# A change to a kernel

A Trainium2 kernel in raw Bass. Each change is traced through the code before it is run; then its result is given, and at the end why.

## The kernel

This version passes the check below. Parts that the changes do not touch are left out, as marked.

~~~python
from contextlib import ExitStack
import numpy as np
import concourse.bass as bass
from concourse import mybir
ALU = mybir.AluOpType
ACT = mybir.ActivationFunctionType
AX = mybir.AxisListType
F32 = mybir.dt.float32
I32 = mybir.dt.int32
F16 = mybir.dt.float16
BF16 = mybir.dt.bfloat16
U8 = mybir.dt.uint8
P = 128
# ... lines 14 to 16 left out
def ceil_div(a, b):
    return -(-a // b)
class Order:
    def __init__(self, sem):
        self.sem, self.n = sem, 0
    def of(self, made):
        made.then_inc(self.sem, 1)
        self.n += 1
        return made
def build_gnn_moe(nc, x, src, dst, W, att_src, att_dst, bias, gamma, beta,
                  Wr, br, ln_g, ln_b, W1, b1, W2, b2, out):
    N, D = x.shape
    HEADS, DH = att_src.shape
    E = src.shape[0]
    NE, _, HID = W1.shape
    KD = D // P
    KH = HID // P
    NT = ceil_div(N, P)
    LAST = N - (NT - 1) * P
# ... lines 36 to 42 left out
    ROW = D + HEADS
    PICK = 2 * HEADS
    TOP = 2
    SAFE_RANGE = 60.0
    FAR_BELOW = -1e38
    FT = (N * TOP - NE) // P + NE
# ... lines 49 to 52 left out
    XROW = D + 4
    W_COL, FIRST_COL = D, D + 2
    X_SCALE = 2.0 ** 11
    node_table = nc.dram_tensor("node_table", (N, ROW), F32, kind="Internal").ap()
    src_pad = nc.dram_tensor("src_pad", (SLOTS_UP, P), I32, kind="Internal").ap()
    dst_pad = nc.dram_tensor("dst_pad", (SLOTS_UP, P), I32, kind="Internal").ap()
# ... lines 59 to 64 stand in the diff
            return ctx.enter_context(nc.semaphore(name))
# ... lines 66 to 69 left out
            def take(self, name, shape, dt=F32):
                t = nc.alloc_sbuf_tensor_at(name, list(shape), dt, offset=self.at)
                self.at += ceil_div(int(np.prod(shape[1:])) * (1 if dt == U8 else 2 if dt in (F16, BF16) else 4), 32) * 32
                assert self.at <= nc.sbuf_usable_end, name
                return t
        small = Region(base)
        ident = small.take("ident", [P, P])
        part = small.take("part", [P, 1])
        eps = small.take("eps", [P, 1])
# ... lines 79 to 82 left out
        iota_free = small.take("iota_free", [P, P])
        ones = small.take("ones", [P, P])
# ... lines 85 to 90 stand in the diff
        vecs = small.take("vecs", [P, VECS])
        expert_cols = small.take("expert_cols", [P, NE, COLS])
# ... lines 93 to 99 left out
        scale = small.take("scale", [P, 3, NE], I32)
# ... lines 101 to 103 left out
        acc = region_acc.take("acc", [P, NT + 1, ROW])
        XR, CR, HR = 8, 4, 3
        PW = 2 * P
# ... lines 107 to 129 left out
        pick_parts = early.take("pick_parts", [P, NT + 1, 3, PICK], BF16)
# ... lines 131 to 134 left out
        GB = 4
# ... lines 136 to 152 left out
        s1w = Region(region_acc.at)
# ... lines 154 to 160 stand in the diff
        own = s1w.take("own", [P, NT, HEADS])
        own2 = s1w.take("own2", [P, NT, HEADS])
# ... lines 163 to 169 left out
        m_row = s1w.take("m_row", [P, 2, P], I32)
        m_row_f = s1w.take("m_row_f", [P, 2, P])
# ... lines 172 to 181 stand in the diff
        m_out = s1w.take("m_out", [P, HEADS])
        m_table = s1w.take("m_table", [P, NT, HEADS])
# ... lines 184 to 192 left out
        NG = 7
        assert NT % NG == 0
        GROUPS = NT // NG
        RB = 5
        BLOCKS = ceil_div(GROUPS, 2)
        s3 = Region(region_w1.at)
# ... lines 199 to 212 stand in the diff
            s3.take(n, [P, NT]) for n in ("mean", "var", "sd1", "v2", "sd2", "gain", "shift"))
        assert s3.at <= w2_end
        tail = Region(w2_end)
        b2_all = Region(w2_end).take("b2_all", [P, NE, D])
        prob = tail.take("prob", [P, NT, NE])
# ... lines 218 to 222 left out
        same = tail.take("same", [P, NE, NT])
        iota_lane = tail.take("iota_lane", [P, P, NG], F16)
        iota_tile = tail.take("iota_tile", [P, FT, NG], F16)
        list_off = tail.take("list_off", [P, BLOCKS, FT])
        meta = tail.take("meta", [P, NT, XROW - D])
# ... lines 228 to 232 left out
        rs1 = tail.take("rs1", [P, NT])
# ... lines 234 to 242 left out
        bank = [ctx.enter_context(nc.psum_tensor(f"bank{i}", [P, 512], F32)) for i in range(8)]
# ... lines 244 to 246 left out
        vector_order = Order(sem("vector_order"))
        edges_padded, last_loaded = sem("edge_lists_padded"), sem("last_dst_loaded")
# ... lines 249 to 255 stand in the diff
        x_stats, x_sd, xn_made = sem("x_stats"), sem("x_sd"), sem("xn_made")
        x_turned, xnT_copied, rows_done, rows_kept = (
            sem(n) for n in ("x_turned", "xnT_copied", "rows_done", "rows_kept"))
# ... lines 259 to 267 left out
        slots_based, vecs_turned, vecs_kept = sem("slots_based"), sem("vecs_turned"), sem("vecs_kept")
# ... lines 269 to 276 stand in the diff
        LISTS_AT = 9
        HALF_SLOTS = SLOTS_UP // 2
        def rows_of(n):
            return LAST if n == NT - 1 else P
# ... lines 281 to 306 left out
        def sync_stage1(e):
# ... lines 308 to 336 left out
            e.dma_start(last_dst[:, :].rearrange("p (c a) -> p c a", a=1),
                        dst_pad.rearrange("(c p) k -> p c k", p=P)[:, :, P - 1:P],
                        allow_slow_non_contiguous=True).then_inc(last_loaded, 16)
# ... lines 340 to 346 left out
        def scalar_loads(e):
            e.dma_start(w_ext[:, :, 0:D], W.rearrange("(k p) n -> p k n", p=P)).then_inc(w_loaded, 16)
# ... lines 349 to 354 stand in the diff
        def scalar_stage1(e):
            e.wait_ge(vector_const, EPS_MADE)
            for n in range(NT + 4):
                if n < NT:
                    e.wait_ge(x_stats, n + 1)
                    e.activation(rstd[:, n:n + 1], ln_stats[:, n, 1:2], ACT.Sqrt, bias=eps[:, :]).then_inc(x_sd, 1)
# ... lines 361 to 368 left out
                if t >= 0:
# ... lines 370 to 376 stand in the diff
                    e.dma_start(dst_rows[g * P:(g + 1) * P, :], raw_row[:, g, :]).then_inc(rows_written, 16)
            e.wait_ge(pool_const, BLANK)
            e.dma_start(x_rows[N:N + P, :], blank[:, :]).then_inc(blanks_written, 16)
            e.dma_start(out[N:N + P, :], blank[:, 0:D]).then_inc(blanks_written, 16)
# ... lines 381 to 383 left out
            e.activation(acc[:, 0:NT, D:ROW], own[:, :, :], ACT.Exp).then_inc(own_weighed, 1)
# ... lines 385 to 456 left out
        def vector_stage1(e):
            def fold():
                e.wait_ge(w_loaded, W_LOADED)
                for k in range(KD):
                    for i in range(2):
                        vector_order.of(e.tensor_tensor(w_att[:, k, i, :], w_ext[:, k, 0:D], att_rows[:, i, :], ALU.mult))
                e.wait_ge(vector_order.sem, vector_order.n)
# ... lines 464 to 469 stand in the diff
# ... lines 470 to 511 left out
        def vector_starts_acc(e):
            vector_order.of(e.tensor_tensor(own2[:, :, :], a_dst_ap, acc[:, 0:NT, D:ROW], ALU.add))
            e.wait_ge(vector_order.sem, vector_order.n)
            vector_order.of(e.scalar_tensor_tensor(own[:, :, :], own2[:, :, :], NEG_SLOPE, own2[:, :, :],
# ... lines 516 to 529 stand in the diff
            e.wait_ge(own_weighed, 2)
            for g in range(GROUPS):
                rows = acc[:, g * NG:(g + 1) * NG, 0:D].rearrange("p n (h d) -> p n h d", d=DH)
                e.tensor_tensor(rows, rows, own_weights[:, g * NG:(g + 1) * NG, :].rearrange("p n (h a) -> p n h a", a=1)
# ... lines 534 to 541 stand in the diff
# ... lines 542 to 547 left out
                if 0 <= i < SLOTS_KEPT:
# ... lines 549 to 557 left out
                    e.transpose(bank[SLOT_TURN[which]][:, 0:P], raw_f[:, which, :], ident[:, :]).then_inc(slots_turned, 1)
# ... lines 559 to 568 left out
# ... lines 569 to 579 stand in the diff
            e.transpose(bank[6][:, 0:VECS], vec_rows[0:VECS, :], ident[0:VECS, 0:VECS]).then_inc(vecs_turned, 1)
        m_sems = {n: sem("max_" + n) for n in ("table", "free", "loads", "gathered", "turned", "scanned", "back", "ready",
# ... lines 582 to 584 left out
        def general_path(e, body):
            e.wait_ge(bound_known, 2)
            e.wait_ge(table_written, TABLE_WRITTEN)
            e.wait_ge(rows_kept, 2 * NT)
# ... lines 589 to 632 left out
                e.transpose(bank[5][0:HEADS, 0:P], m_rows[:, D:ROW], ident[:, :]).then_inc(m_sems["turned"], 1)
# ... lines 634 to 661 left out
                e.wait_ge(m_sems["turned"], i + 1)
# ... lines 663 to 985 left out
        def scalar_edges(e):
# ... lines 987 to 990 left out
            def make_onehotT(b):
# ... lines 992 to 994 left out
                one_where_zero(onehotT[:, b % 2, :], e.activation(onehotT[:, b % 2, :], dst_row[:, b % 2, :], ACT.Abs,
                                                                  bias=minus_one_up[:, :]), onehotT_made)
# ... lines 997 to 1006 left out
# ... lines 1007 to 1012 stand in the diff
                e.activation(weights(b), zbuf[:, 1, :, :], ACT.Exp).then_inc(weighed, 1)
                e.activation(gather_ring[:, b % GB, :, D:ROW], zbuf[:, 1, :, :], ACT.Exp).then_inc(weighed, 1)
# ... lines 1015 to 1020 left out
        def sync_edges(e):
# ... lines 1022 to 1030 left out
            for b in range(BATCHES + 2):
                sync_w1(e, b)
                sync_w2(e, b)
                if b + 3 < BATCHES:
# ... lines 1035 to 1046 stand in the diff
        ROWS_STORED = sum(STORED[1:])
        def wait_x_again(e, g):
# ... lines 1049 to 1057 stand in the diff
        rows_stored = [sem(f"x_rows_stored{i}") for i in range(2)]
        logits_shifted, exps_made, chosen_made, ranked, totals_done = (
            sem(n) for n in ("logits_shifted", "exps_made", "chosen_made", "ranked", "totals_done"))
        meta_made, meta_stored = sem("meta_made"), sem("meta_stored")
# ... lines 1062 to 1069 stand in the diff
        def wait_edges(e):
# ... lines 1071 to 1073 left out
            e.wait_ge(w1_lo_made, PIECES * NE)
# ... lines 1075 to 1081 stand in the diff
            vector_order.of(made)
            e.wait_ge(vector_order.sem, vector_order.n)
        def vector_columns(e):
            e.wait_ge(vector_order.sem, vector_order.n)
            chain(e, e.scalar_tensor_tensor(h_bound[:, :], w1_top[:, :, 0], float(D), w1_top[:, :, 1], ALU.mult, ALU.add))
            vector_order.of(vector_powers(e, SH, slice(0, NE), h_bound[:, :]))
            e.wait_ge(vector_order.sem, vector_order.n)
            e.wait_ge(w1_scaled, NE)
            e.wait_ge(w2_scaled, NE)
            vector_order.of(e.tensor_single_scalar(expert_cols[:, :, PRE_COL:PRE_COL + 1], across(unscale[:, SW1, :], 1),
                                                   1.0 / X_SCALE, ALU.mult))
            vector_order.of(e.tensor_copy(expert_cols[:, :, HS_COL:HS_COL + 1], across(scale[:, SH, :], 1)))
            vector_order.of(e.tensor_tensor(expert_cols[:, :, Y_COL:Y_COL + 1], across(unscale[:, SH, :], 1),
# ... lines 1095 to 1109 stand in the diff
                n = g * NG + i
# ... lines 1111 to 1180 stand in the diff
                e.iota(ap, pattern, base=base, channel_multiplier=step, allow_small_or_imprecise_dtypes=True
                       ).then_inc(iotas_made, 1)
# ... lines 1183 to 1186 left out
            iota(blank_at[:, :], [[0, 1]], N + 1, 1)
            iota(slot_tile[:, 0:PAIRS_F], [[2, PAIRS_F]], 0, 0)
# ... lines 1189 to 1211 stand in the diff
                e.wait_ge(vector_order.sem, vector_order.n)
            def variances(h):
                t = HALVES[h]
                m0, v0, m1, v1 = (bn6[:, t, i] for i in (1, 2, 4, 5))
                join()
                tt(v2[:, t], m0, m1, ALU.subtract)
                tt(rs1[:, t], v0, v1, ALU.add)
                tt(mean[:, t], m0, m1, ALU.add)
                join()
                vector_order.of(e.scalar_tensor_tensor(v2[:, t], v2[:, t], 0.25, v2[:, t], ALU.mult, ALU.mult))
                vector_order.of(e.tensor_single_scalar(mean[:, t], mean[:, t], -0.5, ALU.mult))
                join()
                e.scalar_tensor_tensor(var[:, t], rs1[:, t], 1.0 / D, v2[:, t], ALU.mult, ALU.add).then_inc(var_made, 1)
            def second(h):
                t = HALVES[h]
                e.wait_ge(sd1_made, h + 1)
                vector_order.of(e.reciprocal(rs1[:, t], sd1[:, t]))
                join()
                tt(v2[:, t], var[:, t], rs1[:, t], ALU.mult)
                join()
                e.tensor_tensor(v2[:, t], v2[:, t], rs1[:, t], ALU.mult).then_inc(var2_made, 1)
            def gains(h):
                t = HALVES[h]
                e.wait_ge(sd2_made, h + 1)
                vector_order.of(e.reciprocal(gain[:, t], sd2[:, t]))
                join()
# ... lines 1238 to 1262 stand in the diff
        def vector_route(e):
            def per_tile(ap):
                return ap.rearrange("p (n a) -> p n a", a=1).broadcast_to([P, NT, NE])
            def per_expert(ap):
                return ap.rearrange("p (a h) -> p a h", a=1).broadcast_to([P, NT, NE])
            def tt(o, a, b, op):
                chain(e, e.tensor_tensor(o, a, b, op))
            def reduce_e(o, a, op):
                chain(e, e.tensor_reduce(o, a, AX.X, op))
            Q = eq[:, 0:NT, :]
# ... lines 1273 to 1281 stand in the diff
            e.wait_ge(exps_made, 1)
            reduce_e(peak, pr, ALU.add)
# ... lines 1284 to 1384 left out
            tt(eq[:, :, :], along(slot_odd[:, :]), slots_of(odd_up), ALU.is_ge)
            reduce_e(slot_e[:, 1, :], eq[:, :, :], ALU.add)
# ... lines 1387 to 1413 stand in the diff
            e.matmul(bank[TOT][:, 0:NT * NE], ones[:, :], by_expert, start=True, stop=True).then_inc(totals_done, 1)
            e.matmul(bank[RANK][:, 0:NT * NE], below[:, :], by_expert, start=True, stop=True).then_inc(ranked, 1)
            for i in range(TOP * GROUPS):
                b, at = divmod(i, 2 * TOP)
                e.wait_ge(hots_made, i + 1)
                for j in range(NG):
                    made = e.matmul(bank[LIST][:, b * FT:(b + 1) * FT], lane_hot[:, i % 2, :, j], tile_hot[:, i % 2, :, j],
                                    start=(at == 0 and j == 0),
# ... lines 1422 to 1434 stand in the diff
                e.activation(sd1[:, t], var[:, t], ACT.Sqrt, bias=eps[:, :]).then_inc(sd1_made, 1)
                e.wait_ge(var2_made, h + 1)
                e.activation(sd2[:, t], v2[:, t], ACT.Sqrt, bias=eps[:, :]).then_inc(sd2_made, 1)
            def rows(g):
                e.wait_ge(gains_made, g // 4 + 1)
                wait_stored(e, g)
                for n in range(g * NG, (g + 1) * NG):
                    made = e.activation(acc[:, n, 0:D], acc[:, n, 0:D], ACT.Identity, bias=shift[:, n:n + 1],
                                        scale=gain[:, n:n + 1])
# ... lines 1444 to 1462 stand in the diff
                        ).then_inc(meta_stored, 16)
            e.dma_start(x_rows[(NT - 1) * P:N, D:XROW], meta[0:LAST, NT - 1, :]).then_inc(meta_stored, 16)
            e.wait_ge(experts_known, 1)
# ... lines 1466 to 1477 stand in the diff
        def sync_stage3(e):
            def store(to, of, g, done):
                n, last = g * NG, (g + 1) * NG - 1
                whole = last + 1 if rows_of(last) == P else last
                e.dma_start(to[n * P:whole * P, 0:D].rearrange("(n p) d -> p n d", p=P), of[:, n:whole, 0:D]
                            ).then_inc(done, 16)
                if whole == last:
                    e.dma_start(to[last * P:N, 0:D], of[0:LAST, last, 0:D]).then_inc(done, 16)
            def load(g):
                n, last = g * NG, (g + 1) * NG - 1
                whole = last + 1 if rows_of(last) == P else last
                e.dma_start(r_ring[:, g % RB, 0:whole - n, :],
                            x[n * P:whole * P, :].rearrange("(n p) d -> p n d", p=P)).then_inc(x_again[g % RB], 16)
# ... lines 1491 to 1510 left out
# ... lines 1511 to 1517 stand in the diff
        out_added = sem("out_added")
        XT, HB, YB = (0, 5), (1, 2, 3, 4), (6, 7)
# ... lines 1520 to 1736 left out
        def _(e):
# ... lines 1738 to 1740 left out
# ... lines 1741 to 1747 stand in the diff
# ... lines 1748 to 1791 left out
~~~

## The check

Each version is built for the chip and then run in the instruction-level simulator with its race detector on. The run must end, and the outputs must be finite and agree with the reference within bounds. A version can fail by a data race, a semaphore race, a deadlock, NaN or inf, wrong values, a read of memory that it has not written, or a refusal by the build. The simulator fills memory that was never written with NaN and refuses most reads of bytes that still belong to an earlier tile.

## Change 1, to the kernel above

~~~diff
--- before.py
+++ after.py
@@ -59,6 +59,7 @@
     dst_rows = nc.dram_tensor("dst_rows", (SLOTS_UP, P), U8, kind="Internal").ap()
     segment_max = nc.dram_tensor("segment_max", ((NT + 1) * P, HEADS), F32, kind="Internal").ap()
     x_rows = nc.dram_tensor("x_rows", (N + P, XROW), F32, kind="Internal").ap()
+    x_logits = nc.dram_tensor("x_logits", (P, NT * NE), F32, kind="Internal").ap()
     w2_split = nc.dram_tensor("w2_split", (NE, P, 2, KH * D), F16, kind="Internal").ap()
     with ExitStack() as ctx:
         def sem(name):
@@ -85,6 +86,7 @@
         minus_one_up = small.take("minus_one_up", [P, 1])
         rstd = small.take("rstd", [P, NT])
         x_shift = small.take("x_shift", [P, NT])
+        wrc = small.take("wrc", [P, KD, NE])
         B1_COL, PRE_COL, HS_COL, Y_COL, COLS = 0, KH, KH + 1, KH + 2, KH + 3
         VECS = NE * (KH + 2 * KD)
         assert VECS <= P
@@ -154,7 +156,10 @@
         xt = s1w.take("xt", [P, x_ring, D])
         xn = s1w.take("xn", [P, x_ring, D])
         xnT = s1w.take("xnT", [P, 2, KD, P])
-        w_ext = s1w.take("w_ext", [P, KD, D + PICK])
+        w_ext = s1w.take("w_ext", [P, KD, D + PICK + NE])
+        wr = s1w.take("wr", [P, KD, NE])
+        x_logit = s1w.take("x_logit", [P, NT, NE])
+        sd_again = s1w.take("sd_again", [P, NT])
         att_rows = s1w.take("att_rows", [P, 2, D])
         w_att = s1w.take("w_att", [P, KD, 2, D])
         st6 = s1w.take("st6", [P, x_ring, 6])
@@ -172,10 +177,10 @@
         m_reset = s1w.take("m_reset", [P, 1 + P])
         spare_row = s1w.take("spare_row", [P, 1])
         blank = s1w.take("blank", [P, XROW])
-        pick = s1w.take("pick", [P, NT, PICK])
+        kept = s1w.take("kept", [P, NT, 3, HEADS])
         ln_stats = s1w.take("ln_stats", [P, NT, 2])
         vec_rows = s1w.take("vec_rows", [P, P])
-        pick_rest = s1w.take("pick_rest", [P, NT, PICK])
+        pick_rest = s1w.take("pick_rest", [P, NT, 2, HEADS])
         m_rows = s1w.take("m_rows", [P, ROW])
         m_scan = s1w.take("m_scan", [P, P])
         m_carry = s1w.take("m_carry", [P, 1])
@@ -199,14 +204,23 @@
         r_ring = s3.take("r_ring", [P, RB, NG, D])
         EARLY_W2 = NE // 2
         assert EARLY_W2 * 2 * KH * D * 2 <= s3.at - region_w1.at
-        square = s3.take("square", [P, 2, NG, D])
-        col = s3.take("col", [P, 6, D])
-        bias_row, gamma_row, mean_row, scale_row, sd_row, beta_row = (col[:, i, :] for i in range(6))
-        FR = 4
-        xT = s3.take("xT", [P, FR, KD, P])
+        CHUNK, ACROSS = 4, D + NE
+        CHUNKS = ceil_div(NT, CHUNK)
+        WHOLE = CHUNKS - 1
+        assert NT == WHOLE * CHUNK + 1
+        feat = s3.take("feat", [P, KD, CHUNKS, 6])
+        agg = s3.take("agg", [P, 2, KD, 2])
+        bn_cols = s3.take("bn_cols", [P, 12, KD])
+        bias_col, gamma_col, beta_col, gap_col, mean_col, var_col, sd_col, scale_col, shift_col, rest_col, back_col, gap2_col = (
+            bn_cols[:, i, :] for i in range(12))
+        unit = s3.take("unit", [P, KD, ACROSS])
+        scaled_unit = s3.take("scaled_unit", [P, KD, ACROSS])
+        shifted_unit = s3.take("shifted_unit", [P, KD, ACROSS])
+        shift_rest = s3.take("shift_rest", [P, ACROSS])
+        shift_parts = s3.take("shift_parts", [P, ACROSS], BF16)
+        part_rows = s3.take("part_rows", [P, P], BF16)
+        logits = s3.take("logits", [P, NT, NE])
         bn6 = s3.take("bn6", [P, NT, 6])
-        wr = s3.take("wr", [P, KD, NE])
-        wrc = s3.take("wrc", [P, KD, NE])
         tok = s3.take("tok", [P, NT])
         tok_in_block = s3.take("tok_in_block", [P, 2 * BLOCKS * NG])
         mean, var, sd1, v2, sd2, gain, shift = (
@@ -249,7 +263,7 @@
         FULL = (ET - 1) * P
         EDGES_PADDED = 16 * (8 if E - FULL < P else 6)
         w_loaded, vec_loaded, blanks_written = sem("stage1_weights"), sem("vectors_loaded"), sem("blanks_written")
-        W_LOADED, VEC_LOADED, BLANKS_WRITTEN = 16 * 3, 16 * 3, 16 * 2
+        W_LOADED, VEC_LOADED, BLANKS_WRITTEN = 16 * 4, 16 * 3, 16 * 2
         w_folded = sem("w_folded")
         x_loaded = [sem(f"x_loaded{i}") for i in range(x_ring // 2)]
         table_written = sem("node_table_written")
@@ -269,8 +283,10 @@
         ends_found, all_max_made, bound_known = sem("ends_found"), sem("all_max_made"), sem("bound_known")
         pick_split, rows_clamped, rows_written = sem("pick_split"), sem("dst_rows_clamped"), sem("dst_rows_written")
         shift_made, own_weighed, acc_started = sem("shift_made"), sem("own_weighed"), sem("acc_started")
-        shift_ap = pick[:, 0:NT, HEADS:PICK]
-        a_dst_ap = pick[:, 0:NT, 0:HEADS]
+        assert NE == HEADS
+        a_dst_ap, lx_ap, shift_ap = (kept[:, :, i, :] for i in range(3))
+        pick_ap = kept[:, :, 0:3:2, :]
+        wr_summed, x_logit_made, x_logit_stored = sem("wr_summed"), sem("x_logit_made"), sem("x_logit_stored")
         own_weights = bank[6][:, 0:NT * HEADS].rearrange("p (n h) -> p n h", h=HEADS)
         assert NT % 2 == 1 and x_ring % 2 == 0
         AHEAD_X = 4
@@ -349,6 +365,7 @@
             for i, a in enumerate((att_src, att_dst)):
                 e.dma_start(att_rows[:, i, :], a.rearrange("h d -> (h d)").rearrange("(a n) -> a n", a=1)
                             .broadcast_to([P, D])).then_inc(w_loaded, 16)
+            e.dma_start(wr[:, :, :], Wr.rearrange("(k p) n -> p k n", p=P)).then_inc(w_loaded, 16)
             for at, of in ((0, b1), (NE * KH, ln_g), (NE * (KH + KD), ln_b)):
                 n = NE * of.shape[1] // P
                 e.dma_start(vec_rows[at:at + n, :], of.rearrange("x (c p) -> (x c) p", p=P)).then_inc(vec_loaded, 16)
@@ -370,7 +387,8 @@
                     e.wait_ge(rows_done, t + 1)
                     e.activation(acc[:, t, :], bank[2 + t % 3][:, 0:ROW], ACT.Copy).then_inc(rows_kept, 1)
                     e.wait_ge(rows_kept, 2 * t + 1)
-                    e.activation(pick[:, t, 0:HEADS], bank[2 + t % 3][:, ROW:D + PICK], ACT.Copy).then_inc(rows_kept, 1)
+                    e.activation(kept[:, t, 0:2, :], bank[2 + t % 3][:, ROW:D + PICK + NE].rearrange("p (i h) -> p i h", h=HEADS),
+                                 ACT.Copy).then_inc(rows_kept, 1)
                 g, which = divmod(n - LISTS_AT - 17, 2)
                 if n >= LISTS_AT + 17 and which == 0 and g < SLOT_GROUPS:
                     e.wait_ge(rows_clamped, g + 1)
@@ -464,6 +482,12 @@
                 e.tensor_reduce(w_ext[:, :, D:D + PICK].rearrange("p k (i h) -> p k i h", i=2),
                                 w_att[:, :, :, :].rearrange("p k i (h d) -> p k i h d", d=DH), AX.X, ALU.add
                                 ).then_inc(w_folded, 1)
+                e.wait_ge(wr_summed, 1)
+                for k in range(KD):
+                    vector_order.of(e.scalar_tensor_tensor(wrc[:, k, :], bank[7][:, 0:NE], -1.0 / D, wr[:, k, :],
+                                                           ALU.mult, ALU.add))
+                e.wait_ge(vector_order.sem, vector_order.n)
+                e.tensor_copy(w_ext[:, :, D + PICK:D + PICK + NE], wrc[:, :, :]).then_inc(w_folded, 1)
             for n in range(NT + 4):
                 if n == 2:
                     fold()
@@ -516,14 +540,18 @@
                                                    ALU.mult, ALU.max))
             e.wait_ge(vector_order.sem, vector_order.n)
             e.tensor_tensor(own[:, :, :], own[:, :, :], shift_ap, ALU.subtract).then_inc(shift_made, 1)
-            parts = [pick_parts[:, 0:NT, i, :] for i in range(3)]
-            vector_order.of(e.tensor_copy(parts[0], pick[:, :, :]))
-            e.wait_ge(vector_order.sem, vector_order.n)
-            vector_order.of(e.tensor_tensor(pick_rest[:, :, :], pick[:, :, :], parts[0], ALU.subtract))
-            e.wait_ge(vector_order.sem, vector_order.n)
-            vector_order.of(e.tensor_copy(parts[1], pick_rest[:, :, :]))
-            e.wait_ge(vector_order.sem, vector_order.n)
-            e.tensor_tensor(parts[2], pick_rest[:, :, :], parts[1], ALU.subtract).then_inc(pick_split, 1)
+            parts = [pick_parts[:, 0:NT, i, :].rearrange("p n (i h) -> p n i h", h=HEADS) for i in range(3)]
+            vector_order.of(e.tensor_copy(parts[0], pick_ap))
+            e.wait_ge(vector_order.sem, vector_order.n)
+            vector_order.of(e.tensor_tensor(pick_rest[:, :, :, :], pick_ap, parts[0], ALU.subtract))
+            e.wait_ge(vector_order.sem, vector_order.n)
+            vector_order.of(e.tensor_copy(parts[1], pick_rest[:, :, :, :]))
+            e.wait_ge(vector_order.sem, vector_order.n)
+            e.tensor_tensor(parts[2], pick_rest[:, :, :, :], parts[1], ALU.subtract).then_inc(pick_split, 1)
+            vector_order.of(e.reciprocal(sd_again[:, :], rstd[:, :]))
+            e.wait_ge(vector_order.sem, vector_order.n)
+            e.scalar_tensor_tensor(x_logit[:, :, :], sd_again[:, :].rearrange("p (n a) -> p n a", a=1).broadcast_to([P, NT, NE]),
+                                   1.0, lx_ap, ALU.add, ALU.mult).then_inc(x_logit_made, 1)
             vector_order.of(e.scalar_tensor_tensor(x_shift[:, :], ln_stats[:, :, 0], -1.0, rstd[:, :], ALU.mult, ALU.mult))
             e.wait_ge(vector_order.sem, vector_order.n)
             vector_order.of(e.tensor_single_scalar(rstd[:, :], rstd[:, :], 1.0, ALU.add))
@@ -534,8 +562,13 @@
                                 .broadcast_to([P, NG, HEADS, DH]), ALU.mult).then_inc(acc_started, 1)
         def tensor_stage1(e):
             e.wait_ge(vector_const, IDENT)
+            e.wait_ge(w_loaded, W_LOADED)
+            for k in range(KD):
+                made = e.matmul(bank[7][:, 0:NE], ones[:, :], wr[:, k, :], start=(k == 0), stop=(k == KD - 1))
+            made.then_inc(wr_summed, 1)
             for n in range(NT + 4):
                 if n == LISTS_AT + SLOT_GROUPS:
+                    e.wait_ge(w_folded, 2)
                     e.wait_ge(slots_counted, SLOT_GROUPS)
                     for g in range(SLOT_GROUPS):
                         e.matmul(bank[7][:, g:g + 1], above[:, g * P:(g + 1) * P], ones[:, 0:1], start=True, stop=True
@@ -569,11 +602,11 @@
                 if 0 <= t < NT:
                     e.wait_ge(xnT_copied, t + 1)
                     if t == 0:
-                        e.wait_ge(w_folded, 1)
+                        e.wait_ge(w_folded, 2)
                     if t >= 3:
                         e.wait_ge(rows_kept, 2 * (t - 2))
                     for k in range(KD):
-                        made = e.matmul(bank[2 + t % 3][:, 0:D + PICK], xnT[:, t % 2, k, :], w_ext[:, k, :],
+                        made = e.matmul(bank[2 + t % 3][:, 0:D + PICK + NE], xnT[:, t % 2, k, :], w_ext[:, k, :],
                                         start=(k == 0), stop=(k == KD - 1))
                     made.then_inc(rows_done, 1)
             e.wait_ge(vec_loaded, VEC_LOADED)
@@ -1007,6 +1040,11 @@
             e.wait_ge(slots_kept, SLOTS_KEPT)
             make_onehot(0)
             for b in range(BATCHES):
+                if b == 1:
+                    e.wait_ge(x_logit_made, 1)
+                    e.dma_start(x_logits, x_logit[:, :, :].rearrange("p n e -> p (n e)")).then_inc(x_logit_stored, 16)
+                if b == 4:
+                    e.wait_ge(x_logit_stored, 16)
                 e.wait_ge(scored, b + 1)
                 if b >= 2:
                     e.wait_ge(messages, b - 1)
@@ -1035,12 +1073,14 @@
                     load_row(b + 3)
         stage3_rows = sem("stage3_rows")
         STAGE3_ROWS = 16 * 5
-        normalised, centred, squared, summed_rows, summed_squares = (
-            sem(n) for n in ("normalised", "centred", "squared", "summed_rows", "summed_squares"))
+        normalised, chunk_turned, chunk_kept, chunk_measured = (
+            sem(n) for n in ("normalised", "chunk_turned", "chunk_kept", "chunk_measured"))
+        var_known, shift_unit_made, shift_spread, shift_split, scale_unit_made = (
+            sem(n) for n in ("var_known", "shift_unit_made", "shift_spread", "shift_split", "scale_unit_made"))
         sd_made, below_made, iotas_made = (sem(n) for n in ("sd_made", "below_made", "iotas_made"))
-        IOTAS = 9
+        IOTAS = 19
         x_again = [sem(f"x_again{i}") for i in range(RB)]
-        resid_made, beta_added = sem("resid_made"), sem("beta_added")
+        resid_made = sem("resid_made")
         X_AGAIN = [16 * (1 if rows_of((g + 1) * NG - 1) == P else 3) for g in range(GROUPS)]
         x1_stored = [sem(f"x1_stored{i}") for i in range(3)]
         STORED = [16 * (1 if rows_of((g + 1) * NG - 1) == P else 2) for g in range(GROUPS)]
@@ -1049,9 +1089,7 @@
             e.wait_ge(x_again[g % RB], sum(X_AGAIN[g % RB:g + 1:RB]))
         def wait_stored(e, g):
             e.wait_ge(x1_stored[g % 3], sum(STORED[g % 3:g + 1:3]))
-        wr_summed, wr_centred = sem("wr_summed"), sem("wr_centred")
-        x1_scaled, x1_even, x1_odd = sem("x1_scaled"), sem("x1_even"), sem("x1_odd")
-        x1_turned, xT_copied, raw_done = sem("x1_turned"), sem("xT_copied"), sem("raw_logits_done")
+        x1_scaled, x1_made, logits_kept = sem("x1_scaled"), sem("x1_made"), sem("logits_kept")
         var_made, sd1_made, var2_made, sd2_made, gains_made = (
             sem(n) for n in ("var_made", "sd1_made", "var2_made", "sd2_made", "gains_made"))
         rows_made = sem("rows_made")
@@ -1062,8 +1100,8 @@
         hots_made, hots_used, idx_made, experts_known = (
             sem(n) for n in ("hots_made", "hots_used", "idx_made", "experts_known"))
         w2_ready, b2_loaded = sem("w2_ready"), sem("b2_loaded")
-        RAW, RANK, TOT, LIST = 4, 5, 6, 7
-        LATER = 2
+        RANK, TOT, LIST = 5, 6, 7
+        TURN_RING, X1_RING, SPREAD = 3, 6, 6
         HALVES = (slice(0, 4 * NG), slice(4 * NG, NT))
         def tiles(g):
             return slice(g * NG, (g + 1) * NG)
@@ -1075,7 +1113,7 @@
             e.wait_ge(w2_lo_made, PIECES * NE)
             wait_w2_stored(e, W2_STORED)
         def wait_x1(e, g):
-            e.wait_ge((x1_even, x1_odd)[g % 2], g // 2 + 1)
+            e.wait_ge(x1_made, (g + 1) * NG)
         def across(ap, n):
             return ap.bitcast(F32).rearrange("p (x a) -> p x a", a=1).broadcast_to([P, NE, n])
         def chain(e, made):
@@ -1095,15 +1133,11 @@
                                             across(unscale[:, SW2, :], 1), ALU.mult))
         def scalar_stage3_loads(e):
             wait_edges(e)
-            for to, of in ((bias_row, bias), (gamma_row, gamma), (beta_row, beta)):
-                e.dma_start(to, of.rearrange("(a n) -> a n", a=1).broadcast_to([P, D])).then_inc(stage3_rows, 16)
-            e.dma_start(wr[:, :, :], Wr.rearrange("(k p) n -> p k n", p=P)).then_inc(stage3_rows, 16)
+            for to, of in ((bias_col, bias), (gamma_col, gamma), (beta_col, beta)):
+                e.dma_start(to, of.rearrange("(k p) -> p k", p=P), allow_slow_non_contiguous=True).then_inc(stage3_rows, 16)
+            e.wait_ge(x_logit_stored, 16)
+            e.dma_start(prob[:, :, :].rearrange("p n e -> p (n e)"), x_logits).then_inc(stage3_rows, 16)
             e.dma_start(br_row[:, :], br.rearrange("(a n) -> a n", a=1).broadcast_to([P, NE])).then_inc(stage3_rows, 16)
-        def vector_beta(e, g):
-            e.wait_ge(resid_made, g + 1)
-            e.tensor_tensor(r_ring[:, g % RB, :, :], r_ring[:, g % RB, :, :],
-                            beta_row.rearrange("p (a d) -> p a d", a=1).broadcast_to([P, NG, D]), ALU.add
-                            ).then_inc(beta_added, 1)
         def scalar_resid(e, g):
             wait_x_again(e, g)
             for i in range(NG):
@@ -1111,70 +1145,98 @@
                 made = e.activation(r_ring[:, g % RB, i, :], r_ring[:, g % RB, i, :], ACT.Identity,
                                     bias=x_shift[:, n:n + 1], scale=rstd[:, n:n + 1])
             made.then_inc(resid_made, 1)
+        def tiles_in(c):
+            return range(c * CHUNK, min((c + 1) * CHUNK, NT))
+        def chunk_bank(c, k):
+            return bank[2 * (c % TURN_RING) + k]
         def vector_norm(e):
             wait_edges(e)
             vector_order.of(e.reciprocal(acc[:, 0:NT, D:ROW], acc[:, 0:NT, D:ROW]))
             e.wait_ge(vector_order.sem, vector_order.n)
+            def measure(c):
+                e.wait_ge(chunk_turned, c + 1)
+                nodes = sum(rows_of(n) for n in tiles_in(c))
+                for k in range(KD):
+                    e.bn_stats(feat[:, k, c, :], chunk_bank(c, k)[:, 0:nodes]).then_inc(chunk_measured, 1)
+            c = 0
             for g in range(GROUPS):
                 rows = acc[:, tiles(g), 0:D].rearrange("p n (h d) -> p n h d", d=DH)
                 e.tensor_tensor(rows, rows, acc[:, tiles(g), D:ROW].rearrange("p n (h a) -> p n h a", a=1)
                                 .broadcast_to([P, NG, HEADS, DH]), ALU.mult).then_inc(normalised, 1)
-            vector_columns(e)
+                while tiles_in(c)[-1] < g * NG:
+                    measure(c)
+                    c += 1
+            for c in range(c, CHUNKS):
+                measure(c)
+            e.wait_ge(chunk_measured, KD * CHUNKS)
+            for k in range(KD):
+                vector_order.of(e.bn_aggr(agg[:, 0, k, :], feat[:, k, 0:WHOLE, :].rearrange("p c i -> p (c i)")))
+                vector_order.of(e.bn_aggr(agg[:, 1, k, :], feat[:, k, WHOLE, :]))
+            e.wait_ge(vector_order.sem, vector_order.n)
+            few = LAST / N
+            mean0, var0, mean1, var1 = (agg[:, i, :, j] for i in range(2) for j in range(2))
+            chain(e, e.tensor_tensor(gap_col, mean0, mean1, ALU.subtract))
+            vector_order.of(e.scalar_tensor_tensor(gap2_col, gap_col, few * (1.0 - few), gap_col, ALU.mult, ALU.mult))
+            chain(e, e.scalar_tensor_tensor(mean_col, gap_col, -few, mean0, ALU.mult, ALU.add))
+            chain(e, e.scalar_tensor_tensor(var_col, var0, 1.0 - few, gap2_col, ALU.mult, ALU.add))
+            e.scalar_tensor_tensor(var_col, var1, few, var_col, ALU.mult, ALU.add).then_inc(var_known, 1)
+            e.wait_ge(stage3_rows, STAGE3_ROWS)
+            chain(e, e.tensor_tensor(back_col, mean_col, bias_col, ALU.add))
+            chain(e, e.tensor_tensor(back_col, bias_col, back_col, ALU.subtract))
+            chain(e, e.memset(part_rows[:, :], 0.0))
+            for at in (0, 32, 64):
+                vector_order.of(e.memset(part_rows[at:at + 1, :], 1.0))
             e.wait_ge(iotas_made, IOTAS)
-            e.tensor_copy(iota_lane[:, :, :], iota_free[:, :].rearrange("p (l a) -> p l a", a=1).broadcast_to([P, P, NG]))
-            e.tensor_copy(iota_tile[:, :, :], iota_free[:, 0:FT].rearrange("p (l a) -> p l a", a=1)
-                          .broadcast_to([P, FT, NG]))
             e.tensor_single_scalar(valid[:, :], tok[:, :], float(N), ALU.is_lt)
-            e.memset(same[:, :, :], 1.0)
-            e.memset(meta[:, :, :], 0.0)
             chain(e, e.tensor_scalar(below[:, :], iota_free[:, :], part[:, 0:1], None, ALU.is_gt))
-            e.memset(same[:, :, 0:1], 0.0)
             e.tensor_tensor(tok16[:, :], tok_in_block[:, 0:NT], valid[:, :], ALU.mult).then_inc(below_made, 1)
-            e.wait_ge(summed_rows, GROUPS)
-            e.wait_ge(stage3_rows, STAGE3_ROWS)
-            chain(e, e.scalar_tensor_tensor(mean_row, bank[7][:, 0:D], 1.0 / N, bias_row, ALU.mult, ALU.add))
-            chain(e, e.tensor_tensor(mean_row, bias_row, mean_row, ALU.subtract))
-            for g in range(GROUPS):
-                e.tensor_tensor(acc[:, tiles(g), 0:D], acc[:, tiles(g), 0:D],
-                                mean_row.rearrange("p (a d) -> p a d", a=1).broadcast_to([P, NG, D]), ALU.add
-                                ).then_inc(centred, 1)
-            e.wait_ge(wr_summed, 1)
+            e.wait_ge(sd_made, 1)
+            chain(e, e.reciprocal(scale_col, sd_col))
+            chain(e, e.tensor_tensor(scale_col, scale_col, gamma_col, ALU.mult))
+            chain(e, e.tensor_tensor(shift_col, back_col, scale_col, ALU.mult))
+            chain(e, e.tensor_tensor(shift_col, shift_col, beta_col, ALU.add))
             for k in range(KD):
-                made = e.scalar_tensor_tensor(wrc[:, k, :], bank[RANK][:, 0:NE], -1.0 / D, wr[:, k, :], ALU.mult, ALU.add)
-            made.then_inc(wr_centred, 1)
-            for g in range(RB):
-                vector_beta(e, g)
-            e.wait_ge(sd_made, 1)
-            chain(e, e.reciprocal(scale_row, sd_row))
-            chain(e, e.tensor_tensor(scale_row, scale_row, gamma_row, ALU.mult))
+                e.tensor_scalar(shifted_unit[:, k, :], unit[:, k, :], shift_col[:, k:k + 1], None, ALU.mult
+                                ).then_inc(shift_unit_made, 1)
+            for k in range(KD):
+                e.tensor_scalar(scaled_unit[:, k, :], unit[:, k, :], scale_col[:, k:k + 1], None, ALU.mult
+                                ).then_inc(scale_unit_made, 1)
+            e.wait_ge(shift_spread, 1)
+            spread = bank[SPREAD][:, 0:ACROSS]
+            chain(e, e.tensor_copy(shift_parts[:, :], spread))
+            chain(e, e.tensor_tensor(shift_rest[:, :], spread, shift_parts[:, :], ALU.subtract))
+            e.tensor_copy(shift_parts[32:64, :], shift_rest[32:64, :]).then_inc(shift_split, 1)
+            chain(e, e.tensor_copy(shift_parts[64:P, :], shift_rest[64:P, :]))
+            e.tensor_tensor(shift_parts[64:P, :], shift_rest[64:P, :], shift_parts[64:P, :], ALU.subtract
+                            ).then_inc(shift_split, 1)
         def tensor_norm(e):
-            for g in range(GROUPS):
-                e.wait_ge(normalised, g + 1)
-                for n in range(g * NG, (g + 1) * NG):
-                    r = rows_of(n)
-                    made = e.matmul(bank[7][:, 0:D], ones[0:r, :], acc[0:r, n, 0:D], start=(n == 0), stop=(n == NT - 1))
-                made.then_inc(summed_rows, 1)
-            e.wait_ge(stage3_rows, STAGE3_ROWS)
-            for k in range(KD):
-                made = e.matmul(bank[RANK][:, 0:NE], ones[:, :], wr[:, k, :], start=(k == 0), stop=(k == KD - 1))
-            made.then_inc(wr_summed, 1)
-            for g in range(GROUPS):
-                e.wait_ge(squared, g + 1)
-                for n in range(g * NG, (g + 1) * NG):
-                    r = rows_of(n)
-                    made = e.matmul(bank[6][:, 0:D], ones[0:r, :], square[0:r, g % 2, n % NG, :],
-                                    start=(n == 0), stop=(n == NT - 1))
-                made.then_inc(summed_squares, 1)
+            for c in range(CHUNKS):
+                e.wait_ge(normalised, tiles_in(c)[-1] // NG + 1)
+                if c >= TURN_RING:
+                    e.wait_ge(chunk_kept, KD * (c - TURN_RING + 1))
+                for k in range(KD):
+                    for n in tiles_in(c):
+                        made = e.transpose(chunk_bank(c, k)[:, n % CHUNK * P:(n % CHUNK + 1) * P], acc[:, n, k * P:(k + 1) * P],
+                                           ident[:, :])
+                made.then_inc(chunk_turned, 1)
+            e.wait_ge(shift_unit_made, KD)
+            e.matmul(bank[SPREAD][:, 0:ACROSS], ones[:, :], shifted_unit[:, 0, :], start=True, stop=False)
+            e.matmul(bank[SPREAD][:, 0:ACROSS], ones[:, :], shifted_unit[:, 1, :], start=False, stop=True
+                     ).then_inc(shift_spread, 1)
         def scalar_norm(e):
-            for g in range(RB):
-                scalar_resid(e, g)
-            for g in range(GROUPS):
-                e.wait_ge(centred, g + 1)
-                if g >= 2:
-                    e.wait_ge(summed_squares, g - 1)
-                e.activation(square[:, g % 2, :, :], acc[:, tiles(g), 0:D], ACT.Square).then_inc(squared, 1)
-            e.wait_ge(summed_squares, GROUPS)
-            e.activation(sd_row, bank[6][:, 0:D], ACT.Sqrt, bias=eps[:, :], scale=1.0 / N).then_inc(sd_made, 1)
+            def keep(c):
+                at = tiles_in(c)
+                for k in range(KD):
+                    e.wait_ge(chunk_measured, KD * c + k + 1)
+                    e.activation(acc[:, at[0]:at[-1] + 1, k * P:(k + 1) * P],
+                                 chunk_bank(c, k)[:, 0:len(at) * P].rearrange("p (n m) -> p n m", m=P), ACT.Copy
+                                 ).then_inc(chunk_kept, 1)
+            for c in range(CHUNKS):
+                keep(c)
+                if c % 2 and 3 <= c < 3 + 2 * RB:
+                    scalar_resid(e, (c - 3) // 2)
+            e.wait_ge(var_known, 1)
+            e.activation(sd_col, var_col, ACT.Sqrt, bias=eps[:, :]).then_inc(sd_made, 1)
         def pool_iotas(e):
             wait_edges(e)
             def iota(ap, pattern, base, step):
@@ -1189,23 +1251,32 @@
             iota(slot_tile[:, PAIRS_F:FS], [[1, SINGLES]], 2 * PAIRS_F, 0)
             iota(slot_odd[:, 0:PAIRS_F], [[1, PAIRS_F]], 0, 0)
             iota(slot_odd[:, PAIRS_F:FS], [[1, SINGLES]], 2 * PAIRS_F, 0)
+            iota(iota_lane[:, :, :], [[1, P], [0, NG]], 0, 0)
+            iota(iota_tile[:, :, :], [[1, FT], [0, NG]], 0, 0)
+            e.memset(unit[:, :, :], 0.0).then_inc(iotas_made, 1)
+            e.memset(same[:, :, :], 1.0).then_inc(iotas_made, 1)
+            e.memset(meta[:, :, :], 0.0).then_inc(iotas_made, 1)
+            e.wait_ge(iotas_made, 14)
+            for k in range(KD):
+                e.tensor_copy(unit[:, k, k * (P + NE):k * (P + NE) + P], ident[:, :]).then_inc(iotas_made, 1)
+                e.tensor_copy(unit[:, k, P:P + NE], wrc[:, k, :]).then_inc(iotas_made, 1)
+            e.memset(same[:, :, 0:1], 0.0).then_inc(iotas_made, 1)
+        def x1_bank(n):
+            return bank[n % X1_RING]
+        def by_half(ap):
+            return ap.rearrange("p (k m) -> p k m", m=P)
         def vector_x1(e):
-            def scaled(g):
-                if g == 0:
-                    e.wait_ge(squared, GROUPS)
-                e.tensor_tensor(acc[:, tiles(g), 0:D], acc[:, tiles(g), 0:D],
-                                scale_row.rearrange("p (a d) -> p a d", a=1).broadcast_to([P, NG, D]),
-                                ALU.mult).then_inc(x1_scaled, 1)
-            def whole(g):
-                scaled(g)
-                e.wait_ge(x1_scaled, g + 1)
-                e.wait_ge(beta_added, g + 1)
-                e.tensor_tensor(acc[:, tiles(g), 0:D], acc[:, tiles(g), 0:D], r_ring[:, g % RB, :, :], ALU.add
-                                ).then_inc(x1_even, 1)
-            def stats(g):
-                wait_x1(e, g)
-                for n in range(g * NG, (g + 1) * NG):
-                    vector_order.of(e.bn_stats(bn6[:, n, :], acc[:, n, 0:D]))
+            def x1(n):
+                g = n // NG
+                if n % NG == 0:
+                    e.wait_ge(resid_made, g + 1)
+                e.wait_ge(x1_scaled, n + 1)
+                both = x1_bank(n)[:, 0:KD * (P + NE)].rearrange("p (k m) -> p k m", m=P + NE)[:, :, 0:P]
+                e.tensor_tensor(by_half(acc[:, n, 0:D]), both, by_half(r_ring[:, g % RB, n % NG, :]), ALU.add
+                                ).then_inc(x1_made, 1)
+            def stats(n):
+                e.wait_ge(x1_made, n + 1)
+                vector_order.of(e.bn_stats(bn6[:, n, :], acc[:, n, 0:D]))
             def tt(o, a, b, op):
                 return vector_order.of(e.tensor_tensor(o, a, b, op))
             def join():
@@ -1238,25 +1309,17 @@
                 vector_order.of(e.scalar_tensor_tensor(gain[:, t], gain[:, t], X_SCALE, rs1[:, t], ALU.mult, ALU.mult))
                 join()
                 e.tensor_tensor(shift[:, t], mean[:, t], gain[:, t], ALU.mult).then_inc(gains_made, 1)
-            whole(0)
-            scaled(1)
-            stats(0)
-            whole(2)
-            scaled(3)
-            stats(1)
-            stats(2)
-            whole(4)
-            vector_beta(e, 5)
-            scaled(5)
-            stats(3)
-            vector_beta(e, 6)
-            variances(0)
-            whole(6)
-            second(0)
-            stats(4)
-            gains(0)
-            stats(6)
-            stats(5)
+            for n in range(NT + 1):
+                if n < NT:
+                    x1(n)
+                if n:
+                    stats(n - 1)
+                if n == 4 * NG:
+                    variances(0)
+                if n == 5 * NG:
+                    second(0)
+                if n == 6 * NG:
+                    gains(0)
             variances(1)
             second(1)
             gains(1)
@@ -1273,9 +1336,10 @@
             pr, IE = prob[:, :, :], iota_e[:, :, :]
             peak, at, w0, w1 = (top[:, i, :] for i in range(4))
             by_tile = "p n e -> p e n"
-            e.wait_ge(raw_done, NT)
-            e.wait_ge(vector_order.sem, vector_order.n)
-            tt(pr, bank[RAW][:, 0:NT * NE].rearrange("p (n a) -> p n a", a=NE), per_tile(rs1[:, :]), ALU.mult)
+            e.wait_ge(logits_kept, NT)
+            e.wait_ge(vector_order.sem, vector_order.n)
+            tt(pr, pr, logits[:, :, :], ALU.add)
+            tt(pr, pr, per_tile(rs1[:, :]), ALU.mult)
             tt(pr, pr, per_expert(br_row[:, :]), ALU.add)
             reduce_e(peak, pr, ALU.max)
             e.tensor_tensor(pr, pr, per_tile(peak), ALU.subtract).then_inc(logits_shifted, 1)
@@ -1387,27 +1451,20 @@
             tt(slot_e[:, 0, :], slot_e[:, 0, :], slot_e[:, 1, :], ALU.add)
             chain(e, e.tensor_single_scalar(expert_of_slot_f[:, :], slot_e[:, 0, :], float(LAST_E), ALU.min))
             e.tensor_copy(expert_of_slot[:, :], expert_of_slot_f[:, :]).then_inc(experts_known, 1)
+            vector_columns(e)
         def tensor_stage3(e):
-            def raw(n):
-                q = n % FR
-                e.wait_ge(xT_copied, n + 1)
-                if n == 0:
-                    e.wait_ge(wr_centred, 1)
+            e.wait_ge(chunk_kept, KD * CHUNKS)
+            e.wait_ge(scale_unit_made, KD)
+            e.wait_ge(shift_split, 2)
+            for n in range(NT):
+                if n >= X1_RING:
+                    e.wait_ge(logits_kept, n - X1_RING + 1)
+                e.matmul(x1_bank(n)[:, 0:ACROSS], part_rows[:, :], shift_parts[:, :], start=True, stop=False)
                 for k in range(KD):
-                    made = e.matmul(bank[RAW][:, n * NE:(n + 1) * NE], xT[:, q, k, :], wrc[:, k, :],
-                                    start=(k == 0), stop=(k == KD - 1))
-                made.then_inc(raw_done, 1)
-            for n in range(NT + LATER):
-                if n < NT:
-                    if n % NG == 0:
-                        wait_x1(e, n // NG)
-                    if n >= FR:
-                        e.wait_ge(xT_copied, n - FR + 1)
-                    for k in range(KD):
-                        made = e.transpose(bank[n % FR][:, k * P:(k + 1) * P], acc[:, n, k * P:(k + 1) * P], ident[:, :])
-                    made.then_inc(x1_turned, 1)
-                if n >= LATER:
-                    raw(n - LATER)
+                    at = k * P
+                    made = e.matmul(x1_bank(n)[:, at:at + P + NE], acc[:, n, at:at + P], scaled_unit[:, k, at:at + P + NE],
+                                    start=False, stop=(k == KD - 1))
+                made.then_inc(x1_scaled, 1)
             e.wait_ge(chosen_made, 1)
             e.wait_ge(below_made, 1)
             by_expert = chosen[:, :, :].rearrange("p n e -> p e n")
@@ -1422,13 +1479,10 @@
                                     stop=(j == NG - 1 and (at == 2 * TOP - 1 or i == TOP * GROUPS - 1)))
                 made.then_inc(hots_used, 1)
         def scalar_stage3(e):
-            def turned(g):
+            def keep_logits(g):
                 for n in range(g * NG, (g + 1) * NG):
-                    e.wait_ge(x1_turned, n + 1)
-                    if n >= FR:
-                        e.wait_ge(raw_done, n - FR + 1)
-                    e.activation(xT[:, n % FR, :, :].rearrange("p k m -> p (k m)"), bank[n % FR][:, 0:D], ACT.Copy
-                                 ).then_inc(xT_copied, 1)
+                    e.wait_ge(x1_made, n + 1)
+                    e.activation(logits[:, n, :], x1_bank(n)[:, P:P + NE], ACT.Copy).then_inc(logits_kept, 1)
             def sds(h):
                 t = HALVES[h]
                 e.wait_ge(var_made, h + 1)
@@ -1444,19 +1498,17 @@
                 made.then_inc(rows_made, 1)
             assert GROUPS == RB + 2
             for g in range(4):
-                turned(g)
-                if g in (1, 2):
-                    scalar_resid(e, RB + g - 1)
+                keep_logits(g)
+                if g >= 2:
+                    scalar_resid(e, RB + g - 2)
+            keep_logits(4)
             sds(0)
-            turned(4)
-            rows(0)
-            turned(5)
-            rows(1)
-            turned(6)
+            keep_logits(5)
+            keep_logits(6)
             sds(1)
             e.wait_ge(logits_shifted, 1)
             e.activation(prob[:, :, :], prob[:, :, :], ACT.Exp).then_inc(exps_made, 1)
-            for g in range(2, GROUPS):
+            for g in range(GROUPS):
                 rows(g)
             e.wait_ge(meta_made, 1)
             e.dma_start(x_rows[0:(NT - 1) * P, D:XROW].rearrange("(n p) c -> p n c", p=P), meta[:, 0:NT - 1, :]
@@ -1466,12 +1518,6 @@
             e.dma_start(b2_all[:, :, :].rearrange("p e d -> p (e d)"),
                         b2.rearrange("e d -> (e d)").rearrange("(a n) -> a n", a=1).broadcast_to([P, NE * D])
                         ).then_inc(b2_loaded, 16)
-        def pool_stage3(e):
-            for g in range(1, GROUPS, 2):
-                e.wait_ge(x1_scaled, g + 1)
-                e.wait_ge(beta_added, g + 1)
-                e.tensor_tensor(acc[:, tiles(g), 0:D], acc[:, tiles(g), 0:D], r_ring[:, g % RB, :, :], ALU.add
-                                ).then_inc(x1_odd, 1)
         def vector_stage3(e):
             vector_x1(e)
             vector_route(e)
@@ -1511,7 +1557,6 @@
             for g in range(GROUPS):
                 e.wait_ge(rows_made, g + 1)
                 store(x_rows, acc, g, rows_stored[min(g, 1)])
-            e.wait_ge(raw_done, NT)
             for ee in range(EARLY_W2, NE):
                 load_w2(ee)
         row_loaded = [sem(f"expert_rows_loaded{i}") for i in range(XR)]
@@ -1741,7 +1786,6 @@
             general_path(e, max_moves)
             pool_edges(e, range(GB, BATCHES))
             pool_iotas(e)
-            pool_stage3(e)
             pool_ffn(e)
         @block.scalar
         def _(e):
~~~

### Trace

1. The diff, in order.
- New DRAM `x_logits` (P × NT·NE).
- `wrc` moves to `small`. `w_ext` grows by NE columns, and `wr`, `x_logit`, `sd_again` enter `s1w`. `pick` becomes `kept` [P, NT, 3, HEADS].
- `s3` loses `square`, `col`, `xT` and gains `feat`, `agg`, `bn_cols`, three unit buffers, shift buffers, `part_rows`, `logits`.
- `W_LOADED` becomes 64. The fold also makes `wrc` from bank 7, and stage-1 matmuls are wider.
- `scalar_edges` stores `x_logit`, which is reloaded into `prob`.
- Norm now transposes chunks into banks 0–5, `bn_stats` measures them, ScalarE copies them back to `acc`.
- `pool_iotas` goes to 19. x1 comes from PSUM, and the logits ride in its columns.
- `vector_columns` moves after routing; `pool_stage3` and the `raw_done` waits go.

2. Sizes. `GROUPS == RB + 2` gives 7 groups, so NT = 49. CHUNKS = 13 and WHOLE = 12, and 49 = 12·4+1 meets the assert. `shifted_unit[:, 0]` and `[:, 1]` imply KD = 2, so D = 256. `s3` drops about 24 KiB and gains less than 9 KiB. `s1w` grows by about 2 KiB; its total cannot be formed.

3. Is `wr` there before the first matmul? W, two attention rows and `wr` make four DMAs, 64, and TensorE waits `W_LOADED`. It also reads `ones` after `vector_const >= IDENT`; the line that writes `ones` is left out, so its order stays unproved. Bank 7 is read by VectorE after `wr_summed`. TensorE passes `w_folded >= 2` at t=0 and again before the printed bank-7 slot matmuls. The fold at n == 2 needs only matmuls at the head of the TensorE stream, so no cycle arises there.

4. The columns of `kept`. The copy takes ROW = D+HEADS up to D+PICK+NE, that is a_dst, then the new logit columns, into indices 0 and 1. `pick_ap` selects 0 and 2, the former order. NE == HEADS is asserted. The algebra: `wrc` has zero column sums, so (x + xn)·wrc = (sd + 1)·(xn·wrc). `x_logit` is exactly (1/rstd + 1)·lx, computed before rstd gains 1.0, with waits between. The values agree.

5. Could `x_logit` be overwritten before its DMA finishes? It lies in `s1w`; ScalarE issues the store at b=1 after `x_logit_made` and waits for 16 at b=4. What reuses those bytes, and when, is in lines left out. This remains a residual risk. The reload waits `x_logit_stored`, and its target `prob` is written after `wait_edges`. `STAGE3_ROWS` = 80 matches three columns, `prob` and `br_row`.

6. Chunk ring. Chunk 0 uses banks 0 and 1, chunk 1 banks 2 and 3, chunk 2 banks 4 and 5, chunk 3 banks 0 and 1 after `chunk_kept >= 2`. VectorE measures bank k, then ScalarE copies it after `chunk_measured >= 2c+k+1`, so the two engines never share a bank. The copy overwrites `acc` only after `chunk_turned`, which the last transpose of both halves raises; the Trainium skill's page on TensorE states that MATMULs complete in program order. The last chunk, c=12, waits `normalised >= 7` and `chunk_kept >= 20`. It has LAST columns measured. In the VectorE loop, at g=1 chunk 0 (last tile 3) is measured after group 1 is normalised; chunk 1 ends at tile 7 and waits for g=2. No cycle.

7. Statistics. Twelve 512-node records are aggregated, then joined with the last by few = LAST/N: mean0 − few·gap, and (1−few)·var0 + few·var1 + few(1−few)·gap². That is the right pooled variance. `back_col` is bias − (mean + bias), which gives −mean. Every dependent read has a `chain` or a wait; `mean_col`'s chain also waits out `gap2_col`.

8. Pool count. The nine former increments, two iotas and three memsets make 14, the awaited value. Four copies and `same[:, :, 0:1]` make 19 = `IOTAS`. Unit 0 has the identity at 0:128 and wrc at P; unit 1 has wrc at P and the identity at P+NE. Overlapping writes are separated by the wait at 14.

9. Shift spread. The ones matmul puts the shift on all partitions of bank 6. `shift_parts` gets the high part everywhere, the second part in rows 32:64 and the third in 64:P. `part_rows` is one only at rows 0, 32 and 64, so the three parts sum once. Starts are at 32 and 64, the operands of the matmul are both bf16, and two `shift_split` increments cover the final writes.

10. x1 loop. Tile n uses bank n%6. The first matmul starts all 2P+NE columns; the next two add 0:P+NE and P:2P+NE, so the logits accumulate over both halves. The x1 view picks the two outer halves. ScalarE reads the logits only after `x1_made`, and tile 6 waits `logits_kept >= 1`. Last, n=48 waits 43. The x1 write to `acc` waits `x1_scaled`, after its lhsT reads.

11. Is there a deadlock between residuals and the ring? x1(35) needs `resid_made >= 6`; ScalarE makes it after `keep_logits(2)`, needing 21 tiles. `second(0)` at n=35 waits sd1; ScalarE reaches `sds(0)` after 35 tiles, and x1(34) is already issued. TensorE for n=35 needs only 30 kept. At n=42 `gains(0)` follows sd2. All resolve.

12. Removed `raw_done` before the late w2 loads. Those loads follow `rows_made` 7. Rows follow `logits_shifted`, which follows the read of `logits` and every `x1_scaled`. The removed wait is covered.

13. `vector_columns` now follows the `experts_known` increment. Does an FFN reader of `expert_cols` run first? The FFN lines are left out. A reader waiting for later VectorE work is covered; one waiting only `experts_known` is not. No printed line shows such a reader.

14. Forecast. The ring counts, algebra, flags and increments close. What remains are unprinted links: `ones`, the reuse of `x_logit` and the readers of `expert_cols`. The riskiest new access is the copy of transposed chunks over `acc`, closed by `chunk_measured` behind `chunk_turned`. A pass is most likely, with a data race as the alternative.

Verdict before the run: it passes the check (chance of passing: 70 in 100).

### Result

The version passed the check.

## Why change 1 passed

A near version failed with a data race:

~~~text
RaceCondition: Serialization hazard (Pool instruction with Q7 core 2 writing SBUF partitions 32-47 then Pool instruction with Q7 core 0 writing SBUF partitions 32-47): the earlier instruction is Pool instruction #945 and engine Pool is only synchronized with Pool instructions through #940 when the current instruction issues; two Q7 cores both reading, or both writing, the same 16 SBUF partitions at the same time can corrupt data and hang the Pool engine (seen on trn2 hardware). Make the Pool engine wait for the earlier instruction's completion before it issues the current one.
Earlier instruction:
[cut]
~~~

From that version to this one:

~~~diff
--- before.py
+++ after.py
@@ -1079,5 +1079,5 @@
             sem(n) for n in ("var_known", "shift_unit_made", "shift_spread", "shift_split", "scale_unit_made"))
         sd_made, below_made, iotas_made = (sem(n) for n in ("sd_made", "below_made", "iotas_made"))
-        IOTAS = 23
+        IOTAS = 19
         x_again = [sem(f"x_again{i}") for i in range(RB)]
         resid_made = sem("resid_made")
@@ -1184,4 +1184,7 @@
             chain(e, e.tensor_tensor(back_col, mean_col, bias_col, ALU.add))
             chain(e, e.tensor_tensor(back_col, bias_col, back_col, ALU.subtract))
+            chain(e, e.memset(part_rows[:, :], 0.0))
+            for at in (0, 32, 64):
+                vector_order.of(e.memset(part_rows[at:at + 1, :], 1.0))
             e.wait_ge(iotas_made, IOTAS)
             e.tensor_single_scalar(valid[:, :], tok[:, :], float(N), ALU.is_lt)
@@ -1252,14 +1255,11 @@
             iota(iota_tile[:, :, :], [[1, FT], [0, NG]], 0, 0)
             e.memset(unit[:, :, :], 0.0).then_inc(iotas_made, 1)
-            e.memset(part_rows[:, :], 0.0).then_inc(iotas_made, 1)
             e.memset(same[:, :, :], 1.0).then_inc(iotas_made, 1)
             e.memset(meta[:, :, :], 0.0).then_inc(iotas_made, 1)
-            e.wait_ge(iotas_made, 15)
+            e.wait_ge(iotas_made, 14)
             for k in range(KD):
                 e.tensor_copy(unit[:, k, k * (P + NE):k * (P + NE) + P], ident[:, :]).then_inc(iotas_made, 1)
                 e.tensor_copy(unit[:, k, P:P + NE], wrc[:, k, :]).then_inc(iotas_made, 1)
             e.memset(same[:, :, 0:1], 0.0).then_inc(iotas_made, 1)
-            for at in (0, 32, 64):
-                e.memset(part_rows[at:at + 1, :], 1.0).then_inc(iotas_made, 1)
         def x1_bank(n):
             return bank[n % X1_RING]
~~~

The easiest place to break was the building of `part_rows`, which needs single-row writes at partitions 0, 32 and 64.

In the near version Pool made them with `e.memset(part_rows[at:at + 1, :], 1.0)`, straight after `e.memset(same[:, :, 0:1], 0.0)` and with no wait between. Pool's cores count from an operand's start partition. A full-height memset writes 32-47 with core 2, but a memset starting at 32 writes there with core 0.

The message reports that overlap: core 2, then core 0, with Pool synchronized only through #940. The pair is not named. Likely #945 is the `same` memset: the four `unit` copies and this memset are the five instructions after the last wait. The later one is the `at = 32` memset: of the lines that differ, it alone puts core 0 on partitions 32-47. The rule is the message's, and it concerns partitions, so different buffers do not help.

The passing version issues these writes on VectorE: `chain(e, e.memset(part_rows[:, :], 0.0))`, then the three row memsets under `vector_order`. Later `chain` calls wait for them before `shift_split`, and TensorE reads after `e.wait_ge(shift_split, 2)`. The printed Pool writes left in that block take all partitions from 0, so each core keeps its own partitions. `e.wait_ge(iotas_made, 14)` orders the overlapping `unit` writes.

On a chip. No chip run of this version is shown, and a pass in the simulator leaves that open.

The trace in hindsight. Steps 8 and 9 came nearest: they recounted Pool's 14 and 19 and the rows 0, 32 and 64. Neither asked which engine may write those rows, so the risk the near version met was not weighed.

Step 2 is false in "gains less than 9 KiB": the additions come to 8688 + 226·NE bytes unpadded, above 9216 once NE is 3, and with each buffer padded to 32 bytes they reach 9280 already at NE = 2, the least that `TOP = 2` allows. `s3` still shrinks. "grows by about 2 KiB" is unsupported: it is 196 + 408·NE bytes, and NE is not printed.

Steps 3, 5 and 13 rested on left-out lines (`ones`, reuse of `x_logit`, readers of `expert_cols`); the pass settles them for the simulator's checks only.

To carry over. When a change adds Pool compute writes that start at a nonzero partition, check for a completion wait or an explicit drain between them and neighbouring Pool instructions writing the same 16 partitions from another start, even in other buffers.
